# A change to a kernel

A Trainium2 kernel in Tile. Each change is traced through the code before it is run; then its result is given, and at the end why.

## The inputs

From the reference program:

~~~python
kernel_name = 'mk_gps_d1_gnn_r16_3d0857'
~~~

The reference program's inputs, by name, type and shape:

~~~text
x: float32 [3125, 256]
src: int32 [100000]
dst: int32 [100000]
edge_attr_3: float32 [100000, 3]
L0_gnn_W1: float32 [256, 259]
L0_gnn_b1: float32 [256]
L0_gnn_W2: float32 [256, 512]
L0_mix_Wq: float32 [4, 256, 256]
L0_mix_Wk: float32 [4, 256, 256]
L0_mix_Wv: float32 [4, 256, 256]
L0_mix_Wo: float32 [4, 256, 256]
L0_mix_bo: float32 [4, 256]
L0_mix_ln1_g: float32 [4, 256]
L0_mix_ln1_b: float32 [4, 256]
L0_mix_W1: float32 [4, 256, 1024]
L0_mix_b1: float32 [4, 1024]
L0_mix_W2: float32 [4, 1024, 256]
L0_mix_b2: float32 [4, 256]
L0_mix_ln2_g: float32 [4, 256]
L0_mix_ln2_b: float32 [4, 256]
L0_ffn_gate_w: float32 [256, 16]
L0_ffn_gate_b: float32 [16]
L0_ffn_w1: float32 [16, 256, 512]
L0_ffn_b1: float32 [16, 512]
L0_ffn_w2: float32 [16, 512, 256]
L0_ffn_b2: float32 [16, 256]
L0_ffn_gamma: float32 [256]
L0_ffn_beta: float32 [256]
~~~

## The kernel

This version passes the check below.

~~~python
from contextlib import ExitStack
import concourse.bass as bass
import concourse.tile as tile
from concourse import mybir
from concourse.masks import make_identity
from concourse._compat import with_exitstack
F32 = mybir.dt.float32
I32 = mybir.dt.int32
AF = mybir.ActivationFunctionType
ALU = mybir.AluOpType
AX = mybir.AxisListType
PSUM = bass.MemoryType.PSUM
DRAM = bass.MemoryType.DRAM
N = 3125
D = 256
P = 128
TP = 125
NT = N // TP
KC = D // P
NE = 100000
NCH = (NE + P - 1) // P
G = 8
NG = (NCH + G - 1) // G
NCP = NG * G
S = 4
SC = G // S
W = P // S
NS = NG * S
ROWS = 26 * P
DEPTH = 4
HEADS = 8
DH = D // HEADS
FF = 1024
NF = FF // P
BLOCKS = [range(0, 4), range(4, 8), range(8, 12), range(12, 16), range(16, 20), range(20, 23),
          range(23, NT)]
BT = 4
E = 16
K = 2
EF = 512
NEF = EF // P
ST = 2 * P
CAPT = (N + ST - 1) // ST
CAP = (CAPT + 1) * ST
NST = (K * N + E * (ST - 1)) // ST
GB = 5
EW = KC * EF + NEF * D + NEF + D
EPS = 1e-5
def rows_bcast(ap, parts):
    return bass.AP(tensor=ap.tensor, offset=ap.offset, ap=[[0, parts], [1, ap.shape[-1]]])
def groups(n, size):
    return [range(i, min(i + size, n)) for i in range(0, n, size)]
@with_exitstack
def gps_layer(ctx: ExitStack, tc: tile.TileContext, a, out):
    nc = tc.nc
    def cols(t0, n=1):
        return slice(t0 * TP, (t0 + n) * TP)
    consts = ctx.enter_context(tc.tile_pool(name="consts", bufs=1))
    ident = consts.tile([P, P], F32, name="ident")
    make_identity(nc, ident)
    xm = consts.tile([TP, NT, D], F32, name="xm")
    mv = consts.tile([TP, NT, 2], F32, name="mv")
    rstd = consts.tile([TP, NT], F32, name="rstd")
    eps = consts.tile([TP, 1], F32, name="eps")
    nc.vector.memset(eps, EPS)
    def stats(pool, src, t):
        st = pool.tile([TP, 6], F32, tag="bnst", name="bnst", bufs=3)
        nc.vector.bn_stats(st, src)
        nc.vector.bn_aggr(mv[:, t, :], st)
    def finish_stats(r):
        rs = slice(r[0], r[-1] + 1)
        nc.scalar.activation(rstd[:, rs], mv[:, rs, 1], AF.Ln, bias=eps)
        nc.scalar.activation(rstd[:, rs], rstd[:, rs], AF.Exp, scale=-0.5)
    def normalize(dst, src, t):
        nc.vector.tensor_scalar(dst, src, mv[:, t, 0:1], rstd[:, t:t + 1],
                                op0=ALU.subtract, op1=ALU.mult)
    with ExitStack() as ph:
        big = ph.enter_context(tc.tile_pool(name="big", bufs=1))
        wts = ph.enter_context(tc.tile_pool(name="wts", bufs=1))
        tmp = ph.enter_context(tc.tile_pool(name="tmp", bufs=1))
        edge = ph.enter_context(tc.tile_pool(name="edge", bufs=2))
        dram = ph.enter_context(tc.tile_pool(name="dram", bufs=1, space=DRAM))
        psum = ph.enter_context(tc.tile_pool(name="psum", bufs=5, space=PSUM))
        ps_w = ph.enter_context(tc.tile_pool(name="ps_w", bufs=1, space=PSUM))
        ps_s = ph.enter_context(tc.tile_pool(name="ps_s", bufs=1, space=PSUM))
        def mm_tile(name):
            return psum.tile([P, 512], F32, tag="mm", name=name)
        def transposed(src, n, name):
            ps = mm_tile(name).rearrange("p (c m) -> p c m", c=KC)
            for c in range(KC):
                for i in range(n):
                    nc.tensor.transpose(ps[:, c, i * TP:(i + 1) * TP], src[:, i, c * P:(c + 1) * P],
                                        ident[:TP, :TP])
            return ps[:, :, :n * TP]
        qT = big.tile([P, KC, N], F32, name="qT")
        hNT = big.tile([P, KC, N + W], F32, name="hNT")
        lnp = consts.tile([P, DEPTH, 4, KC], F32, name="lnp")
        ffb = consts.tile([P, DEPTH, NF], F32, name="ffb")
        onesr = consts.tile([1, P], F32, name="onesr")
        nc.vector.memset(onesr, 1.0)
        bmask = consts.tile([P, P], F32, name="bmask")
        nc.vector.memset(bmask, 0.0)
        for h in range(P // DH):
            nc.vector.memset(bmask[h * DH:(h + 1) * DH, h * DH:(h + 1) * DH], 1.0)
        xh1s = [big.tile([TP, BT, D + 1], F32, name=f"xh1_{i}") for i in range(2)]
        for xh1 in xh1s:
            nc.vector.memset(xh1[:, :, D:], 1.0)
        msum = big.tile([P, KC, D + 1], F32, name="msum")
        kmax = [big.tile([P, KC], F32, name=f"kmax{i}") for i in range(2)]
        src_i = edge.tile([P, NCP], I32, name="src_i", bufs=1)
        dst_i = edge.tile([P, NCP], I32, tag="gat", name="dst_i", bufs=4)
        drel = edge.tile([P, NCP], F32, name="drel", bufs=1)
        slot = edge.tile([P, W], F32, name="slot", bufs=1)
        base_i = edge.tile([1, NS], I32, name="base_i", bufs=1)
        far_i = edge.tile([1, 1], I32, name="far_i", bufs=1)
        w1h = wts.tile([P, KC, D], F32, tag="wo", name="w1h")
        w1w = edge.tile([64, D], F32, name="w1w", bufs=1)
        b1 = tmp.tile([TP, D], F32, tag="b2", name="b1")
        proj = dram.tile([N, D], F32, name="proj")
        xnT_d = dram.tile([P, KC, N], F32, name="xnT_d")
        nc.gpsimd.memset(hNT, 0.0)
        xv = a["x"].rearrange("(t p) d -> p t d", p=TP)
        for r in BLOCKS:
            nc.sync.dma_start(xm[:, r[0]:r[-1] + 1, :], xv[:, r[0]:r[-1] + 1, :])
        nc.sync.dma_start(w1h, a["gnn_W1h"].rearrange("(c p) n -> p c n", p=P))
        for b in range(2):
            nc.sync.dma_start(w1w[b * 32:b * 32 + 3, :], a["gnn_W1w"])
        nc.sync.dma_start(b1, rows_bcast(a["gnn_b1"], TP))
        nc.sync.dma_start(src_i, a["src_c"])
        nc.sync.dma_start(dst_i, a["dst_c"])
        nc.sync.dma_start(lnp, a["mix_ln"])
        nc.sync.dma_start(ffb, a["mix_b1"])
        wt = {}
        def load(l, *names):
            for k in names:
                rows, n = a["mix_" + k].shape[1:]
                wt[k] = wts.tile([P, rows // P, n], F32, tag=k.lower(), name="w" + k.lower())
                nc.sync.dma_start(wt[k], a["mix_" + k][l].rearrange("(c p) n -> p c n", p=P))
        load(0, "Wk", "Wq", "Wv")
        nc.gpsimd.iota(slot, pattern=[[1, W]], base=0, channel_multiplier=0,
                       allow_small_or_imprecise_dtypes=True)
        nc.vector.tensor_copy(drel, dst_i)
        strips = drel.rearrange("p (g j) -> p g j", j=SC)
        least = edge.tile([P, NS], F32, name="least", bufs=1)
        nc.vector.tensor_reduce(least, strips, axis=AX.X, op=ALU.min)
        lcol = edge.tile([P, 1], F32, name="lcol", bufs=1)
        for s0 in range(0, NS, NG):
            part = least[:, s0:s0 + NG]
            ps = mm_tile("least_ps")[:NG, :P]
            nc.tensor.transpose(ps, part, ident)
            nc.vector.tensor_reduce(lcol[:NG], ps, axis=AX.X, op=ALU.min)
            ps = mm_tile("base_ps")[:, :NG]
            nc.tensor.transpose(ps, lcol[:NG].to_broadcast([NG, P]), ident[:NG, :NG])
            nc.vector.tensor_copy(part, ps)
        nc.vector.tensor_copy(base_i, least[:1, :])
        nc.vector.tensor_tensor(strips, strips, least[:, :, None].to_broadcast([P, NS, SC]),
                                op=ALU.subtract)
        for p0, p1 in ((NE % P, 2 * (NE % P)), (2 * (NE % P), P)):
            nc.vector.memset(drel[p0:p1, NCH - 1:NCH], -1.0)
        nc.vector.memset(drel[:, NCH:], -1.0)
        most = edge.tile([P, 1], F32, name="most", bufs=1)
        nc.vector.tensor_reduce(most, drel, axis=AX.X, op=ALU.max)
        ps = mm_tile("most_ps")[:1, :P]
        nc.tensor.transpose(ps, most, ident)
        nc.vector.tensor_reduce(most[:1], ps, axis=AX.X, op=ALU.max)
        nc.vector.tensor_scalar(far_i, most[:1], float(W), None, op0=ALU.is_ge)
        for r in BLOCKS:
            for t in r:
                stats(tmp, xm[:, t, :], t)
            finish_stats(r)
            for t in r:
                normalize(xm[:, t, :], xm[:, t, :], t)
            xnT = tmp.tile([P, KC, BT * TP], F32, tag="hT", name="xnT", bufs=2)
            for q in groups(len(r), 2):
                t0, n, o = r[q[0]], len(q), q[0] * TP
                ps = transposed(xm[:, t0:t0 + n, :], n, "xnT_ps")
                nc.scalar.copy(xnT[:, :, o:o + n * TP], ps)
            nc.sync.dma_start(xnT_d[:, :, cols(r[0], len(r))], xnT[:, :, :len(r) * TP])
            for q in groups(len(r), 2):
                t0, n, o = r[q[0]], len(q), q[0]
                pp = mm_tile("proj_ps")[:TP].rearrange("p (i d) -> p i d", d=D)
                for i in range(n):
                    for c in range(KC):
                        nc.tensor.matmul(pp[:, i, :], xnT[:, c, cols(o + i)], w1h[:, c, :],
                                         start=(c == 0), stop=(c == KC - 1))
                pj = tmp.tile([TP, 2, D], F32, tag="pj", name="pj", bufs=2)
                nc.vector.tensor_add(pj[:, :n, :], pp[:, :n, :],
                                     b1[:, None, :].to_broadcast([TP, n, D]))
                nc.sync.dma_start(proj[t0 * TP:(t0 + n) * TP, :].rearrange("(i p) d -> p i d", p=TP),
                                  pj[:, :n, :])
        def load_half(q):
            gat = edge.tile([P, G // 2, D], F32, name="gat", bufs=4)
            ea = edge.tile([64, SC * P], F32, name="ea")
            for b in range(2):
                e0 = (2 * q + b) * SC * P
                nc.sync.dma_start(ea[b * 32:b * 32 + 3, :], a["eaT"][:, e0:e0 + SC * P])
            for j in range(G // 2):
                c = q * (G // 2) + j
                nc.gpsimd.indirect_dma_start(
                    out=gat[:, j, :], out_offset=None, in_=proj,
                    in_offset=bass.IndirectOffsetOnAxis(ap=src_i[:, c:c + 1], axis=0))
            return gat, ea
        bases = []
        NH = 2 * NG
        def edges():
            ahead = [load_half(0), load_half(1)]
            pq = hot = osb = prev = None
            for q in range(NH + 2):
                if osb is not None:
                    g = q // 2 - 1
                    pt = mm_tile("win_ps")[:, :KC * P].rearrange("p (c m) -> p c m", c=KC)
                    for c in range(KC):
                        nc.tensor.transpose(pt[:, c, :], osb[:, c * P:(c + 1) * P], ident)
                    for s in range(S):
                        win = hNT[:, :, bass.ds(bases[g * S + s], W)]
                        nc.vector.tensor_add(win, win, pt[:, :, s * W:(s + 1) * W])
                    osb = None
                if prev is not None:
                    g, h = divmod(q - 1, 2)
                    if h == 0:
                        pq = ps_s.tile([P, D], F32, name="pq")
                        hot = edge.tile([P, G, W], F32, name="hot")
                        nc.vector.tensor_tensor(hot, slot[:, None, :].to_broadcast([P, G, W]),
                                                drel[:, g * G:(g + 1) * G, None].to_broadcast([P, G, W]),
                                                op=ALU.is_equal)
                    for i in range(SC):
                        for b in range(2):
                            s = 2 * h + b
                            nc.tensor.matmul(pq[s * W:(s + 1) * W, :], hot[:, s * SC + i, :],
                                             prev[:, b * SC + i, :], start=(i == 0), stop=(i == SC - 1))
                    if h == 1:
                        osb = edge.tile([P, D], F32, name="osb")
                        nc.scalar.copy(osb, pq)
                    prev = None
                if q < NH:
                    if q % 4 == 0:
                        s0 = q * S // 2
                        bases.extend(nc.values_load_multi_w_load_instructions(
                            base_i[:, s0:min(s0 + 2 * S, NS)], engines=[mybir.EngineType.DVE], min_val=0,
                            max_val=N - 1, skip_runtime_bounds_check_because="a dst is a node")[1])
                    gat, ea = ahead.pop(0)
                    if q + 2 < NH:
                        ahead.append(load_half(q + 2))
                    pw = ps_w.tile([P, 2, SC, D], F32, name="pw")
                    for i in range(SC):
                        for b in range(2):
                            nc.tensor.matmul(pw[:, b, i, :], ea[b * 32:b * 32 + 3, i * P:(i + 1) * P],
                                             w1w[b * 32:b * 32 + 3, :], start=True, stop=True)
                    for b in range(2):
                        msg = gat[:, b * SC:(b + 1) * SC, :]
                        nc.vector.tensor_add(msg, msg, pw[:, b])
                        nc.scalar.activation(msg, msg, AF.Relu)
                    prev = gat
                yield
        scale = float(DH) ** -0.25
        NB = len(BLOCKS)
        edge_steps = edges()
        total = NT * (DEPTH * (4 * D + 2 * TP * KC + 2 * P * KC + 2 * (D + 1) + 2 * D) + DEPTH *
                      (2 * D + P * KC + 2 * NF * TP + NF * D))
        credit = 0.0
        def worked(columns):
            nonlocal credit
            credit += columns * (NH + 2) / total
            while credit >= 1.0:
                credit -= 1.0
                next(edge_steps, None)
        def affine(dst, ps, l, which):
            nc.scalar.activation(dst[:, 0, :], ps[:, 0, :], AF.Identity,
                                 scale=lnp[:, l, which, 0:1], bias=lnp[:, l, which + 1, 0:1])
            nc.vector.tensor_scalar(dst[:, 1, :], ps[:, 1, :], lnp[:, l, which, 1:2],
                                    lnp[:, l, which + 1, 1:2], op0=ALU.mult, op1=ALU.add)
        def pairs(b):
            r = BLOCKS[b]
            return [(r[q[0]], q[0], len(q)) for q in groups(len(r), 2)]
        st = {}
        def stage_stats(b):
            for t in BLOCKS[b]:
                stats(tmp, xm[:, t, :], t)
        def stage_ln1(b):
            r = BLOCKS[b]
            finish_stats(r)
            xh1 = xh1s[b % 2]
            for i, t in enumerate(r):
                normalize(xh1[:, i, :D], xm[:, t, :], t)
        def stage_t1(l, b):
            hT = tmp.tile([P, KC, BT * TP], F32, tag="hT", name="hT", bufs=2)
            st["hT", b] = hT
            for t0, o, n in pairs(b):
                ps = transposed(xh1s[b % 2][:, o:o + n, :D], n, "hT_ps")
                affine(hT[:, :, cols(o, n)], ps, l, 0)
                worked(n * KC * P)
        def stage_k(l, b):
            hT, m = st["hT", b], len(BLOCKS[b]) * TP
            old, new = kmax[(b + 1) % 2], kmax[b % 2]
            here = new if b == 0 else tmp.tile([P, KC], F32, name="here", bufs=2)
            pss = []
            for c in range(KC):
                ps = mm_tile("k_ps")[:, :m]
                for h in range(KC):
                    nc.tensor.matmul(ps, wt["Wk"][:, h, c * P:(c + 1) * P], hT[:, h, :m],
                                     start=(h == 0), stop=(h == KC - 1))
                nc.vector.tensor_reduce(here[:, c:c + 1], ps, axis=AX.X, op=ALU.max)
                pss.append(ps)
            if b > 0:
                nc.vector.tensor_max(new, here, old)
                alpha = tmp.tile([P, KC], F32, name="alpha", bufs=2)
                st["alpha", b] = alpha
                nc.vector.tensor_sub(alpha, old, new)
                nc.scalar.activation(alpha, alpha, AF.Exp, scale=scale)
            neg = tmp.tile([P, KC], F32, name="neg", bufs=2)
            nc.vector.tensor_scalar(neg, new, -scale, None, op0=ALU.mult)
            ekT = tmp.tile([P, KC, BT * TP], F32, name="ekT")
            st["ekT", b] = ekT
            for c in range(KC):
                nc.scalar.activation(ekT[:, c, :m], pss[c], AF.Exp, scale=scale, bias=neg[:, c:c + 1])
            worked(2 * KC * m)
        def stage_q(l, b):
            hT = st["hT", b]
            qs = tmp.tile([TP, BT, D], F32, name="qs")
            st["qs", b] = qs
            for t0, o, n in pairs(b):
                ps = mm_tile("q_ps")[:TP].rearrange("p (i d) -> p i d", d=D)
                for i in range(n):
                    for c in range(KC):
                        nc.tensor.matmul(ps[:, i, :], hT[:, c, cols(o + i)], wt["Wq"][:, c, :],
                                         start=(c == 0), stop=(c == KC - 1))
                qv = ps[:, :n, :].rearrange("p i (h d) -> p (i h) d", d=DH)
                qf = qs[:, o:o + n, :].rearrange("p i (h d) -> p (i h) d", d=DH)
                qm = tmp.tile([TP, 2 * HEADS], F32, name="qm", bufs=2)[:, :n * HEADS]
                qr = tmp.tile([TP, 2 * HEADS], F32, name="qr", bufs=2)[:, :n * HEADS]
                nc.vector.tensor_reduce(qm, qv, axis=AX.X, op=ALU.max)
                nc.vector.tensor_sub(qf, qv, qm[:, :, None].to_broadcast([TP, n * HEADS, DH]))
                nc.scalar.activation(qs[:, o:o + n, :], qs[:, o:o + n, :], AF.Exp, scale=scale)
                nc.vector.tensor_reduce(qr, qf, axis=AX.X, op=ALU.add)
                nc.vector.reciprocal(qr, qr)
                nc.vector.tensor_mul(qf, qf, qr[:, :, None].to_broadcast([TP, n * HEADS, DH]))
                worked(n * KC * D)
        def stage_ek(l, b):
            ekT, r = st["ekT", b], BLOCKS[b]
            ek = tmp.tile([TP, BT, D], F32, name="ek")
            st["ek", b] = ek
            for t0, o, n in pairs(b):
                ps = mm_tile("ek_ps")[:TP].rearrange("p (i d) -> p i d", d=D)
                for i in range(n):
                    for c in range(KC):
                        nc.tensor.transpose(ps[:, i, c * P:(c + 1) * P], ekT[:, c, cols(o + i)], ident)
                nc.scalar.copy(ek[:, o:o + n, :], ps[:, :n, :])
                worked(n * KC * P)
        def stage_qT(l, b):
            for t0, o, n in pairs(b):
                ps = transposed(st["qs", b][:, o:o + n, :], n, "qT_ps")
                nc.scalar.copy(qT[:, :, cols(t0, n)], ps)
                worked(n * KC * P)
        def stage_m(l, b):
            n = len(BLOCKS[b])
            for c in range(KC):
                ps = mm_tile("m_ps")[:, :D + 1]
                for i in range(n):
                    nc.tensor.matmul(ps, st["ek", b][:, i, c * P:(c + 1) * P], xh1s[b % 2][:, i, :],
                                     start=(i == 0), stop=(i == n - 1))
                if b == 0:
                    nc.vector.tensor_copy(msum[:, c, :], ps)
                else:
                    nc.vector.scalar_tensor_tensor(msum[:, c, :], msum[:, c, :],
                                                   st["alpha", b][:, c:c + 1], ps,
                                                   op0=ALU.mult, op1=ALU.add)
            worked(n * KC * (D + 1))
        def context(l):
            nonlocal mo
            bo = tmp.tile([P, D], F32, name="bo")
            nc.sync.dma_start(bo, rows_bcast(a["mix_bo"][l], P))
            mean = tmp.tile([P, KC, D], F32, name="mean")
            ksr = tmp.tile([P, KC], F32, name="ksr")
            nc.vector.reciprocal(ksr, msum[:, :, D])
            for c in range(KC):
                nc.vector.tensor_scalar(mean[:, c, :], msum[:, c, :D], ksr[:, c:c + 1], None, op0=ALU.mult)
            worked(NT * D)
            ps = mm_tile("meanT_ps").rearrange("p (h m) -> p h m", h=KC)
            for h in range(KC):
                for c in range(KC):
                    nc.tensor.transpose(ps[:, h, c * P:(c + 1) * P], mean[:, c, h * P:(h + 1) * P], ident)
            meanT = tmp.tile([P, KC, D], F32, name="meanT")
            affine(meanT, ps, l, 0)
            worked(NT * D / 2)
            ps = mm_tile("ctx_ps")[:, :D].rearrange("p (c m) -> p c m", c=KC)
            for c in range(KC):
                for h in range(KC):
                    nc.tensor.matmul(ps[:, c, :], wt["Wv"][:, h, c * P:(c + 1) * P],
                                     meanT[:, h, c * P:(c + 1) * P],
                                     start=(h == 0), stop=(h == KC - 1))
            ctxT = tmp.tile([P, KC, P], F32, name="ctxT")
            nc.vector.tensor_mul(ctxT, ps, bmask[:, None, :].to_broadcast([P, KC, P]))
            worked(NT * D / 2)
            ps = mm_tile("mo_ps").rearrange("p (c d) -> p c d", c=KC)
            mo = tmp.tile([P, KC, D], F32, name="mo")
            for c in range(KC):
                nc.tensor.matmul(ps[:, c, :], ctxT[:, c, :], wt["Wo"][:, c, :], start=True, stop=True)
            nc.vector.scalar_tensor_tensor(mo, bo[:, None, :].to_broadcast([P, KC, D]), 1.0 / HEADS, ps,
                                           op0=ALU.mult, op1=ALU.add)
        def stage_y(l, b):
            for t0, o, n in pairs(b):
                ps = mm_tile("y_ps")[:TP].rearrange("p (i d) -> p i d", d=D)
                for i in range(n):
                    for c in range(KC):
                        nc.tensor.matmul(ps[:, i, :], qT[:, c, cols(t0 + i)], mo[:, c, :],
                                         start=(c == 0), stop=(c == KC - 1))
                xs = xm[:, t0:t0 + n, :]
                nc.vector.tensor_add(xs, xs, ps[:, :n, :])
                for t in range(t0, t0 + n):
                    stats(tmp, xm[:, t, :], t)
                worked(n * KC * D)
        def stage_ln2(b):
            r = BLOCKS[b]
            finish_stats(r)
            xh = tmp.tile([TP, BT, D], F32, name="xh")
            st["xh", b] = xh
            for i, t in enumerate(r):
                normalize(xh[:, i, :], xm[:, t, :], t)
            xs = xm[:, r[0]:r[-1] + 1, :]
            nc.gpsimd.tensor_add(xs, xs, b2[:, None, :].to_broadcast([TP, len(r), D]))
        def stage_t2(l, b):
            h2T = tmp.tile([P, KC, BT * TP], F32, name="h2T")
            st["h2T", b] = h2T
            for t0, o, n in pairs(b):
                ps = transposed(st["xh", b][:, o:o + n, :], n, "h2T_ps")
                affine(h2T[:, :, cols(o, n)], ps, l, 2)
                worked(n * KC * P)
        def stage_f1(l, b):
            m = len(BLOCKS[b]) * TP
            gT = tmp.tile([P, NF, BT * TP], F32, name="gT")
            st["gT", b] = gT
            for f in range(NF):
                ps = mm_tile("f1_ps")[:, :m]
                for c in range(KC):
                    nc.tensor.matmul(ps, wt["W1"][:, c, f * P:(f + 1) * P], st["h2T", b][:, c, :m],
                                     start=(c == 0), stop=(c == KC - 1))
                nc.scalar.activation(gT[:, f, :m], ps, AF.Gelu, bias=ffb[:, l, f:f + 1])
                worked(KC * m)
        def stage_f2(l, b):
            for t0, o, n in pairs(b):
                ps = mm_tile("f2_ps")[:TP].rearrange("p (i d) -> p i d", d=D)
                for i in range(n):
                    for f in range(NF):
                        nc.tensor.matmul(ps[:, i, :], st["gT", b][:, f, cols(o + i)], wt["W2"][:, f, :],
                                         start=(f == 0), stop=(f == NF - 1))
                    worked(NF * D)
                xs = xm[:, t0:t0 + n, :]
                nc.vector.tensor_add(xs, xs, ps[:, :n, :])
        mo = b2 = None
        with tc.manual_schedule(engines={mybir.EngineType.PE, mybir.EngineType.Activation}):
            for b in range(NB + 1):
                if b < NB:
                    stage_stats(b)
                    stage_ln1(b)
                    stage_t1(0, b)
                if b > 0:
                    stage_ek(0, b - 1)
                    stage_qT(0, b - 1)
                if b < NB:
                    stage_k(0, b)
                    stage_q(0, b)
                if b > 0:
                    stage_m(0, b - 1)
            for l in range(DEPTH):
                more = l + 1 < DEPTH
                load(l, "Wo", "W1", "W2")
                b2 = tmp.tile([TP, D], F32, name="b2")
                nc.sync.dma_start(b2, rows_bcast(a["mix_b2"][l], TP))
                context(l)
                if more:
                    load(l + 1, "Wk", "Wq", "Wv")
                stage_y(l, 0)
                stage_ln2(0)
                stage_t2(l, 0)
                for b in range(NB):
                    stage_f1(l, b)
                    if more and b > 1:
                        stage_ek(l + 1, b - 2)
                        stage_qT(l + 1, b - 2)
                    if b + 1 < NB:
                        stage_y(l, b + 1)
                    if more and b > 1:
                        stage_m(l + 1, b - 2)
                    if more and b > 0:
                        stage_t1(l + 1, b - 1)
                    if b + 1 < NB:
                        stage_ln2(b + 1)
                    stage_f2(l, b)
                    if more:
                        stage_stats(b)
                    if more and b > 0:
                        stage_k(l + 1, b - 1)
                    if b + 1 < NB:
                        stage_t2(l, b + 1)
                    if more and b > 0:
                        stage_q(l + 1, b - 1)
                    if more:
                        stage_ln1(b)
                if more:
                    stage_ek(l + 1, NB - 2)
                    stage_qT(l + 1, NB - 2)
                    stage_t1(l + 1, NB - 1)
                    stage_m(l + 1, NB - 2)
                    stage_k(l + 1, NB - 1)
                    stage_q(l + 1, NB - 1)
                    stage_ek(l + 1, NB - 1)
                    stage_qT(l + 1, NB - 1)
                    stage_m(l + 1, NB - 1)
            for _ in edge_steps:
                pass
        def any_order():
            table = dram.tile([ROWS, D], F32, name="table")
            before = edge.tile([P, P], F32, tag="least", name="before", bufs=1)
            spare = edge.tile([P, 1], F32, name="spare", bufs=1)
            nc.vector.memset(before, 1.0)
            nc.gpsimd.affine_select(out=before, in_=before, compare_op=ALU.is_gt, fill=0.0, base=0,
                                    pattern=[[-1, P]], channel_multiplier=1)
            nc.gpsimd.iota(spare, pattern=[[0, 1]], base=N, channel_multiplier=1,
                           allow_small_or_imprecise_dtypes=True)
            nc.vector.memset(hNT, 0.0)
            for k in range(ROWS // P):
                nc.sync.dma_start(table[k * P:(k + 1) * P, :], hNT[:, 0, :D])
            def chunk(e0, n):
                si = edge.tile([P, 1], I32, name="si")
                di = edge.tile([P, 1], I32, name="di")
                df = edge.tile([P, 1], F32, name="df")
                cnt = edge.tile([P, 1], F32, name="cnt")
                tgt = edge.tile([P, 1], F32, name="tgt")
                idx = edge.tile([P, 1], I32, name="idx")
                drow = edge.tile([1, P], I32, name="drow", bufs=1)
                ea = edge.tile([64, SC * P], F32, name="ea")
                same = edge.tile([P, 2, P], F32, tag="hot", name="same")
                gat = edge.tile([P, G // 2, D], F32, name="gat", bufs=4)
                osb = edge.tile([P, D], F32, name="osb")
                ds = bass.ds(e0, n)
                nc.sync.dma_start(si[:n], a["src"][ds].rearrange("(p o) -> p o", o=1))
                nc.sync.dma_start(di[:n], a["dst"][ds].rearrange("(p o) -> p o", o=1))
                nc.sync.dma_start(drow[:1, :n], a["dst"][ds].rearrange("(o p) -> o p", o=1))
                nc.sync.dma_start(ea[:3, :n], a["eaT"][:, ds])
                nc.gpsimd.indirect_dma_start(
                    out=gat[:n, 0, :], out_offset=None, in_=proj,
                    in_offset=bass.IndirectOffsetOnAxis(ap=si[:n], axis=0))
                nc.vector.tensor_copy(df[:n], di[:n])
                nc.vector.tensor_copy(gat[:1, 1, :n], drow[:1, :n])
                ps = mm_tile("row_ps")
                nc.tensor.matmul(ps[:n, :n], onesr[:1, :n], gat[:1, 1, :n], start=True, stop=True)
                nc.vector.tensor_scalar(same[:n, 0, :n], ps[:n, :n], df[:n], None, op0=ALU.is_equal)
                nc.vector.scalar_tensor_tensor(same[:n, 1, :n], same[:n, 0, :n], 1.0, before[:n, :n],
                                               op0=ALU.mult, op1=ALU.mult, accum_out=cnt[:n])
                nc.vector.tensor_scalar(tgt[:n], df[:n], -1.0, spare[:n], op0=ALU.mult, op1=ALU.add)
                nc.vector.scalar_tensor_tensor(tgt[:n], cnt[:n], 0.0, tgt[:n], op0=ALU.is_gt, op1=ALU.mult)
                nc.vector.tensor_add(idx[:n], tgt[:n], df[:n])
                pw = ps_w.tile([P, 2, SC, D], F32, name="pw")
                nc.tensor.matmul(pw[:n, 0, 0, :], ea[:3, :n], w1w[:3], start=True, stop=True)
                nc.vector.tensor_add(gat[:n, 0, :], gat[:n, 0, :], pw[:n, 0, 0, :])
                nc.scalar.activation(gat[:n, 0, :], gat[:n, 0, :], AF.Relu)
                nc.tensor.matmul(pw[:n, 1, 0, :], same[:n, 0, :n], gat[:n, 0, :], start=True, stop=True)
                nc.scalar.copy(osb[:n, :], pw[:n, 1, 0, :])
                nc.gpsimd.indirect_dma_start(
                    out=table, out_offset=bass.IndirectOffsetOnAxis(ap=idx[:n], axis=0),
                    in_=osb[:n, :], in_offset=None, compute_op=ALU.add)
            with tc.For_i(0, NE - NE % P, P) as e0:
                chunk(e0, P)
            chunk(NE - NE % P, NE % P)
            for t in range(NT):
                gat = edge.tile([P, G // 2, D], F32, name="gat", bufs=4)
                nc.sync.dma_start(gat[:TP, :1, :], table[t * TP:(t + 1) * TP, None, :])
                nc.vector.tensor_copy(hNT[:, :, cols(t)], transposed(gat[:TP, :1, :], 1, "tab_ps"))
        far = nc.values_load(far_i, min_val=0, max_val=1,
                             skip_runtime_bounds_check_because="the result of a comparison")
        with tc.If(far > 0):
            any_order()
        w2g = wts.tile([P, 2 * KC, D], F32, tag="w1", name="w2g")
        nc.sync.dma_start(w2g, a["gnn_W2"].rearrange("(c p) n -> p c n", p=P))
        for r in BLOCKS:
            xnT = tmp.tile([P, KC, BT * TP], F32, tag="hT", name="xnT", bufs=2)
            nc.sync.dma_start(xnT[:, :, :len(r) * TP], xnT_d[:, :, cols(r[0], len(r))])
            xr = tmp.tile([TP, BT, D], F32, tag="ek", name="xr")
            nc.sync.dma_start(xr[:, :len(r), :], xv[:, r[0]:r[-1] + 1, :])
            xs = xm[:, r[0]:r[-1] + 1, :]
            nc.gpsimd.tensor_add(xs, xs, xr[:, :len(r), :])
            hl = tmp.tile([TP, BT, D], F32, tag="qs", name="hl")
            ss = tmp.tile([TP, BT], F32, name="ss", bufs=2)
            for q in groups(len(r), 2):
                t0, n, o = r[q[0]], len(q), q[0]
                ps = mm_tile("h_ps")[:TP].rearrange("p (i d) -> p i d", d=D)
                for i in range(n):
                    for c in range(KC):
                        nc.tensor.matmul(ps[:, i, :], xnT[:, c, cols(o + i)], w2g[:, c, :],
                                         start=(c == 0), stop=False)
                    for c in range(KC):
                        nc.tensor.matmul(ps[:, i, :], hNT[:, c, cols(t0 + i)], w2g[:, KC + c, :],
                                         start=False, stop=(c == KC - 1))
                nc.scalar.activation(hl[:, o:o + n, :], ps[:, :n, :], AF.Relu)
                for i in range(o, o + n):
                    sq = tmp.tile([TP, D], F32, tag="pj", name="sq", bufs=2)
                    nc.vector.scalar_tensor_tensor(sq, hl[:, i, :], 1.0, hl[:, i, :], op0=ALU.mult,
                                                   op1=ALU.mult, accum_out=ss[:, i:i + 1])
            ss = ss[:, :len(r)]
            nc.vector.tensor_scalar(ss, ss, 1e-24, None, op0=ALU.max)
            nc.scalar.activation(ss, ss, AF.Ln)
            nc.scalar.activation(ss, ss, AF.Exp, scale=-0.5)
            for i, t in enumerate(r):
                nc.vector.scalar_tensor_tensor(xm[:, t, :], hl[:, i, :], ss[:, i:i + 1], xm[:, t, :],
                                               op0=ALU.mult, op1=ALU.add)
                stats(tmp, xm[:, t, :], t)
    with ExitStack() as ph:
        big = ph.enter_context(tc.tile_pool(name="big2", bufs=1))
        wts = ph.enter_context(tc.tile_pool(name="wts2", bufs=3))
        tmp = ph.enter_context(tc.tile_pool(name="tmp2", bufs=2))
        dram = ph.enter_context(tc.tile_pool(name="dram2", bufs=1, space=DRAM))
        ps_f = ph.enter_context(tc.tile_pool(name="ps_f", bufs=4, space=PSUM))
        psum = ph.enter_context(tc.tile_pool(name="psum2", bufs=4, space=PSUM))
        def mm_tile(name):
            return psum.tile([P, 512], F32, tag="mm", name=name)
        def transposed(src, n, name):
            ps = mm_tile(name).rearrange("p (c m) -> p c m", c=KC)
            for c in range(KC):
                for i in range(n):
                    nc.tensor.transpose(ps[:, c, i * TP:(i + 1) * TP], src[:, i, c * P:(c + 1) * P],
                                        ident[:TP, :TP])
            return ps[:, :, :n * TP]
        acc = big.tile([TP, NT, D], F32, name="acc")
        gw = big.tile([P, KC, E], F32, name="gw")
        gb = big.tile([TP, E], F32, name="gb")
        gamma = big.tile([TP, D], F32, name="gamma")
        beta = big.tile([TP, D], F32, name="beta")
        nc.sync.dma_start(gw, a["ffn_gate_w"].rearrange("(c p) n -> p c n", p=P))
        nc.sync.dma_start(gb, rows_bcast(a["ffn_gate_b"], TP))
        nc.sync.dma_start(gamma, rows_bcast(a["ffn_gamma"], TP))
        nc.sync.dma_start(beta, rows_bcast(a["ffn_beta"], TP))
        nodes = dram.tile([E * CAP, D], F32, name="nodes")
        outs = dram.tile([NST * ST, D], F32, name="outs")
        eid = big.tile([TP, E], F32, name="eid")
        nc.gpsimd.iota(eid, pattern=[[1, E]], base=0, channel_multiplier=0,
                       allow_small_or_imprecise_dtypes=True)
        earlier = big.tile([TP, TP], F32, name="earlier")
        nc.vector.memset(earlier, 1.0)
        nc.gpsimd.affine_select(out=earlier, in_=earlier, compare_op=ALU.is_gt, fill=0.0, base=0,
                                pattern=[[1, TP]], channel_multiplier=-1)
        every = big.tile([TP, TP], F32, name="every")
        nc.vector.memset(every, 1.0)
        lps = ps_f.tile([P, 512], F32, tag="fm", name="l_ps")[:TP, :NT * E].rearrange(
            "p (t e) -> p t e", e=E)
        finish_stats(range(NT))
        for g, r in enumerate(groups(NT, 2)):
            t0, n = r[0], len(r)
            for t in r:
                normalize(acc[:, t, :], xm[:, t, :], t)
            xs = xm[:, t0:t0 + n, :]
            nc.gpsimd.tensor_add(xs, xs, beta[:, None, :].to_broadcast([TP, n, D]))
            ps = transposed(acc[:, t0:t0 + n, :], n, "yT_ps")
            yT = tmp.tile([P, KC, 2 * TP], F32, name="yT")
            if g % 2:
                nc.vector.tensor_copy(yT[:, :, :n * TP], ps)
            else:
                nc.scalar.copy(yT[:, :, :n * TP], ps)
            for i, t in enumerate(r):
                for c in range(KC):
                    nc.tensor.matmul(lps[:, t, :], yT[:, c, i * TP:(i + 1) * TP], gw[:, c, :],
                                     start=(c == 0), stop=(c == KC - 1))
        lg = big.tile([TP, NT, E], F32, name="lg")
        top = big.tile([TP, NT, 8], F32, name="top")
        which = big.tile([TP, NT, 8], mybir.dt.uint32, name="which")
        whichf = big.tile([TP, NT, K], F32, name="whichf")
        hot = big.tile([TP, NT * K, E], F32, name="hot")
        sel = big.tile([TP, NT, E], F32, name="sel")
        run = big.tile([TP, NT + 1, E], F32, name="run")
        pos = big.tile([TP, NT, E], F32, name="pos")
        gate = big.tile([TP, NT, K], F32, name="gate")
        gsum = big.tile([TP, NT], F32, name="gsum")
        at_f = big.tile([TP, NT * K], F32, name="at_f")
        at = big.tile([TP, NT * K], I32, name="at")
        nc.vector.tensor_scalar(run[:, 0, :], eid, float(CAP), None, op0=ALU.mult)
        for r in groups(NT, GB):
            t0, n = r[0], len(r)
            tt, kk = slice(t0, t0 + n), slice(t0 * K, (t0 + n) * K)
            nc.vector.tensor_add(lg[:, tt, :], lps[:, tt, :], gb[:, None, :].to_broadcast([TP, n, E]))
            for t in r:
                nc.vector.max(top[:, t, :], lg[:, t, :])
                nc.vector.max_index(which[:, t, :], top[:, t, :], lg[:, t, :])
            nc.vector.tensor_copy(whichf[:, tt, :], which[:, tt, :K])
            wf = whichf[:, tt, :].rearrange("p t k -> p (t k)")
            nc.vector.tensor_tensor(hot[:, kk, :], eid[:, None, :].to_broadcast([TP, n * K, E]),
                                    wf[:, :, None].to_broadcast([TP, n * K, E]), op=ALU.is_equal)
            hk = hot[:, kk, :].rearrange("p (t k) e -> p t k e", k=K)
            nc.vector.tensor_add(sel[:, tt, :], hk[:, :, 0, :], hk[:, :, 1, :])
            ps = mm_tile("rank_ps")[:TP, :2 * GB * E].rearrange("p (b t e) -> p b t e", b=2, e=E)
            nc.tensor.matmul(ps[:, 0, :n, :], earlier, sel[:, tt, :], start=True, stop=True)
            nc.tensor.matmul(ps[:, 1, :n, :], every, sel[:, tt, :], start=True, stop=True)
            for i, t in enumerate(r):
                nc.vector.tensor_add(run[:, t + 1, :], run[:, t, :], ps[:, 1, i, :])
            nc.vector.tensor_add(pos[:, tt, :], run[:, tt, :], ps[:, 0, :n, :])
            mine = tmp.tile([TP, GB, K, E], F32, name="mine")
            nc.vector.tensor_mul(mine[:, :n], hk, pos[:, tt, None, :].to_broadcast([TP, n, K, E]))
            nc.vector.tensor_reduce(at_f[:, kk], mine[:, :n].rearrange("p t k e -> p (t k) e"),
                                    axis=AX.X, op=ALU.add)
            nc.vector.tensor_copy(at[:, kk], at_f[:, kk])
            for t in r:
                for k in range(K):
                    i = nc.gpsimd.indirect_dma_start(
                        out=nodes, out_offset=bass.IndirectOffsetOnAxis(
                            ap=at[:, t * K + k:t * K + k + 1], axis=0),
                        in_=acc[:, t, :], in_offset=None)
                    tc.declare_no_dep(i.ins, group="dispatch", reason="every slot has one node")
                    tc.add_to_no_dep_group("dispatch", i.ins)
            nc.vector.tensor_sub(gate[:, tt, 1], top[:, tt, 1], top[:, tt, 0])
            nc.scalar.activation(gate[:, tt, 1], gate[:, tt, 1], AF.Exp)
            nc.vector.tensor_scalar(gsum[:, tt], gate[:, tt, 1], 1.0, None, op0=ALU.add)
            nc.vector.reciprocal(gate[:, tt, 0], gsum[:, tt])
            nc.vector.tensor_mul(gate[:, tt, 1], gate[:, tt, 1], gate[:, tt, 0])
        cnt = big.tile([TP, E], F32, name="cnt")
        cnt_i = big.tile([TP, E], I32, name="cnt_i")
        upto = big.tile([TP, E], F32, name="upto")
        one = big.tile([TP, E], F32, name="one")
        shift = big.tile([TP, E], F32, name="shift")
        nc.vector.memset(one, 1.0)
        nc.vector.tensor_sub(cnt, run[:, NT, :], run[:, 0, :])
        nc.vector.tensor_scalar(cnt_i, cnt, float(ST - 1), None, op0=ALU.add)
        nc.vector.tensor_scalar(cnt_i, cnt_i, ST.bit_length() - 1, None, op0=ALU.logical_shift_right)
        nc.vector.tensor_copy(cnt, cnt_i)
        nc.vector.tensor_tensor_scan(upto, one, cnt, 0.0, op0=ALU.mult, op1=ALU.add)
        nc.vector.tensor_sub(shift, upto, cnt)
        nc.vector.scalar_tensor_tensor(shift, shift, float(ST), run[:, 0, :], op0=ALU.mult,
                                       op1=ALU.subtract)
        tid = big.tile([1, NST], F32, name="tid")
        done = big.tile([1, NST, E], F32, name="done")
        tile_e = big.tile([1, NST], F32, name="tile_e")
        tile_r = big.tile([1, NST], F32, name="tile_r")
        tile_i = big.tile([1, 2, NST], I32, name="tile_i")
        nc.gpsimd.iota(tid, pattern=[[1, NST]], base=0, channel_multiplier=0,
                       allow_small_or_imprecise_dtypes=True)
        nc.vector.tensor_tensor(done, upto[:1, None, :].to_broadcast([1, NST, E]),
                                tid[:, :, None].to_broadcast([1, NST, E]), op=ALU.is_le)
        nc.vector.tensor_reduce(tile_e, done, axis=AX.X, op=ALU.add)
        nc.vector.tensor_scalar(tile_e, tile_e, float(E - 1), None, op0=ALU.min)
        nc.vector.tensor_mul(done, done, cnt[:1, None, :].to_broadcast([1, NST, E]))
        nc.vector.tensor_reduce(tile_r, done, axis=AX.X, op=ALU.add)
        nc.vector.tensor_sub(tile_r, tid, tile_r)
        nc.vector.tensor_scalar(tile_r, tile_r, float(CAPT - 1), float(ST), op0=ALU.min, op1=ALU.mult)
        nc.vector.scalar_tensor_tensor(tile_r, tile_e, float(CAP), tile_r, op0=ALU.mult, op1=ALU.add)
        nc.vector.tensor_scalar(tid, tid, upto[:1, E - 1:E], None, op0=ALU.is_lt)
        nc.vector.tensor_mul(tile_r, tile_r, tid)
        nc.vector.tensor_copy(tile_i[:, 0, :], tile_e)
        nc.vector.tensor_copy(tile_i[:, 1, :], tile_r)
        mine = big.tile([TP, NT * K, E], F32, name="mine2")
        back_f = big.tile([TP, NT * K], F32, name="back_f")
        back = big.tile([TP, NT * K], I32, name="back")
        nc.vector.tensor_mul(mine, hot, shift[:, None, :].to_broadcast([TP, NT * K, E]))
        nc.vector.tensor_reduce(back_f, mine, axis=AX.X, op=ALU.add)
        nc.vector.tensor_add(back, back_f, at_f)
        SP = [mybir.EngineType.SP]
        end_i = big.tile([1, E], I32, name="end_i")
        zero = big.tile([P, 2, D], F32, name="zero")
        nc.gpsimd.memset(zero, 0.0)
        nc.vector.tensor_copy(end_i, run[:1, NT, :])
        for e0 in range(0, E, 8):
            ends = nc.values_load_multi_w_load_instructions(
                end_i[:, e0:e0 + 8], engines=SP, min_val=0, max_val=(E - 1) * CAP + N,
                skip_runtime_bounds_check_because="an expert has N nodes at most")[1]
            for end in ends:
                i = nc.sync.dma_start(
                    nodes[bass.ds(end, ST), :].rearrange("(i p) d -> p i d", p=P), zero)
                tc.declare_no_dep(i.ins, group="dispatch", reason="past the rows that have a node")
                tc.add_to_no_dep_group("dispatch", i.ins)
        which_e, first = [], []
        def load_tile(i):
            if i % 8 == 0:
                ii = slice(i, min(i + 8, NST))
                which_e.extend(nc.values_load_multi_w_load_instructions(
                    tile_i[:, 0, ii], engines=SP, min_val=0, max_val=E - 1,
                    skip_runtime_bounds_check_because="cut off above at E - 1")[1])
                first.extend(nc.values_load_multi_w_load_instructions(
                    tile_i[:, 1, ii], engines=SP, min_val=0, max_val=E * CAP - ST,
                    skip_runtime_bounds_check_because="its parts are cut off above")[1])
            ew = wts.tile([P, EW], F32, name="ew")
            yg = wts.tile([P, 2, D], F32, name="yg")
            nc.sync.dma_start(yg, nodes[bass.ds(first[i], ST), :].rearrange("(i p) d -> p i d", p=P))
            nc.sync.dma_start(ew, a["ffn_w"][bass.ds(which_e[i], 1), :, :].rearrange(
                "o p n -> p (o n)"))
            return ew, yg
        ahead = [load_tile(0), load_tile(1)]
        for i in range(NST):
            ew, yg = ahead.pop(0)
            if i + 2 < NST:
                ahead.append(load_tile(i + 2))
            ew1 = ew[:, :KC * EF].rearrange("p (c n) -> p c n", c=KC)
            ew2 = ew[:, KC * EF:KC * EF + NEF * D].rearrange("p (f n) -> p f n", f=NEF)
            eb1 = ew[:, EW - D - NEF:EW - D]
            eb2 = ew[:, EW - D:]
            ps = mm_tile("ygT_ps").rearrange("p (c m) -> p c m", c=KC)
            for c in range(KC):
                for h in range(2):
                    nc.tensor.transpose(ps[:, c, h * P:(h + 1) * P], yg[:, h, c * P:(c + 1) * P], ident)
            ygT = tmp.tile([P, KC, ST], F32, name="ygT")
            nc.scalar.copy(ygT, ps)
            hs = tmp.tile([P, NEF, ST], F32, name="hs")
            for f0 in range(0, NEF, 2):
                ps = ps_f.tile([P, 512], F32, tag="fm", name="e1_ps").rearrange("p (f m) -> p f m", f=2)
                for f in (f0, f0 + 1):
                    for c in range(KC):
                        nc.tensor.matmul(ps[:, f - f0, :], ew1[:, c, f * P:(f + 1) * P], ygT[:, c, :],
                                         start=(c == 0), stop=(c == KC - 1))
                nc.vector.tensor_scalar(hs[:, f0, :], ps[:, 0, :], eb1[:, f0:f0 + 1], 0.0,
                                        op0=ALU.add, op1=ALU.max)
                nc.scalar.activation(hs[:, f0 + 1, :], ps[:, 1, :], AF.Relu,
                                     bias=eb1[:, f0 + 1:f0 + 2])
            ps = mm_tile("e2_ps").rearrange("p (h d) -> p h d", d=D)
            for h in range(2):
                for f in range(NEF):
                    nc.tensor.matmul(ps[:, h, :], hs[:, f, h * P:(h + 1) * P], ew2[:, f, :],
                                     start=(f == 0), stop=(f == NEF - 1))
            o = tmp.tile([P, 2, D], F32, name="o", bufs=3)
            nc.vector.tensor_add(o, ps, eb2[:, None, :].to_broadcast([P, 2, D]))
            nc.scalar.dma_start(outs[i * ST:(i + 1) * ST, :].rearrange("(i p) d -> p i d", p=P), o)
        for t in range(NT):
            for k in range(K):
                og = tmp.tile([TP, D], F32, name="og", bufs=6)
                nc.gpsimd.indirect_dma_start(
                    out=og, out_offset=None, in_=outs,
                    in_offset=bass.IndirectOffsetOnAxis(ap=back[:, t * K + k:t * K + k + 1], axis=0))
                nc.vector.scalar_tensor_tensor(acc[:, t, :], og, gate[:, t, k:k + 1], acc[:, t, :],
                                               op0=ALU.mult, op1=ALU.add)
            stats(tmp, acc[:, t, :], t)
        ov = out.rearrange("(t p) d -> p t d", p=TP)
        for r in groups(NT, 5):
            t0, n = r[0], len(r)
            tt = slice(t0, t0 + n)
            finish_stats(r)
            for t in r:
                normalize(acc[:, t, :], acc[:, t, :], t)
            ys = acc[:, tt, :]
            nc.vector.tensor_mul(ys, ys, gamma[:, None, :].to_broadcast([TP, n, D]))
            nc.gpsimd.tensor_add(ys, ys, xm[:, tt, :])
            nc.sync.dma_start(ov[:, tt, :], ys)
def device_arrays(inputs):
    import numpy as np
    i = {k: np.asarray(v) for k, v in inputs.items()}
    fill = NCP * P - NE
    def chunked(v):
        return np.concatenate([v, np.repeat(v[-1:], fill)]).reshape(NCP, P).T
    def per_partition(v):
        w = v.reshape(*v.shape[:-1], -1, P)
        return np.moveaxis(w, -1, 0)
    d = {"x": i["x"], "eaT": np.pad(i["edge_attr_3"].T, ((0, 0), (0, fill))), "src": i["src"], "dst": i["dst"]}
    d["src_c"], d["dst_c"] = chunked(i["src"]), chunked(i["dst"])
    w1 = i["L0_gnn_W1"]
    d["gnn_W1h"], d["gnn_W1w"] = w1[:, :D].T, w1[:, D:].T
    d["gnn_b1"] = i["L0_gnn_b1"]
    d["gnn_W2"] = i["L0_gnn_W2"].T
    m = {k[7:]: v for k, v in i.items() if k.startswith("L0_mix_")}
    d["mix_ln"] = per_partition(np.stack([m["ln1_g"], m["ln1_b"], m["ln2_g"], m["ln2_b"]], 1))
    d["mix_b1"] = per_partition(m["b1"])
    for k in ("Wk", "Wq", "Wv", "Wo", "bo", "W1", "W2", "b2"):
        d["mix_" + k] = m[k]
    f = {k[7:]: v for k, v in i.items() if k.startswith("L0_ffn_")}
    for k in ("gate_w", "gate_b", "gamma", "beta"):
        d["ffn_" + k] = f[k]
    def by_partition(w):
        return np.moveaxis(w.reshape(E, -1, P, w.shape[-1]), 2, 1).reshape(E, P, -1)
    d["ffn_w"] = np.concatenate([by_partition(f["w1"]), by_partition(f["w2"]),
                                 np.moveaxis(f["b1"].reshape(E, NEF, P), 2, 1),
                                 np.broadcast_to(f["b2"][:, None, :], (E, P, D))], -1)
    return {k: np.ascontiguousarray(v) for k, v in d.items()}
def kernel(**inputs):
    import concourse.bacc as bacc
    from concourse.bass_utils import run_bass_kernel_spmd
    nc = bacc.Bacc("TRN2", target_bir_lowering=False, num_devices=1)
    arrays = device_arrays(inputs)
    aps = {k: nc.dram_tensor(k, v.shape, mybir.dt.from_np(v.dtype), kind="ExternalInput").ap()
           for k, v in arrays.items()}
    out = nc.dram_tensor("out", (N, D), F32, kind="ExternalOutput").ap()
    with tile.TileContext(nc) as tc:
        gps_layer(tc, aps, out)
    r = run_bass_kernel_spmd(nc, [arrays], core_ids=[0])
    return r.results[0]["out"]
~~~

## The check

Each version is built for the chip and then run in the instruction-level simulator with its race detector on. The run must end, and the outputs must be finite and agree with the reference within bounds. A version can fail by a data race, a semaphore race, a deadlock, NaN or inf, wrong values, a read of memory that it has not written, or a refusal by the build. The simulator fills memory that was never written with NaN and refuses most reads of bytes that still belong to an earlier tile. Tile gives a tile its slot at its first write; tiles of one tag take their slots in the order in which the code first writes them, while other ready work may be reordered; a deadlock over slots is found when the kernel is built.

## Change 1, to the kernel above

~~~diff
--- before.py
+++ after.py
@@ -61,16 +61,24 @@
     xm = consts.tile([TP, NT, D], F32, name="xm")
     mv = consts.tile([TP, NT, 2], F32, name="mv")
     rstd = consts.tile([TP, NT], F32, name="rstd")
-    eps = consts.tile([TP, 1], F32, name="eps")
-    nc.vector.memset(eps, EPS)
     def stats(pool, src, t):
         st = pool.tile([TP, 6], F32, tag="bnst", name="bnst", bufs=3)
         nc.vector.bn_stats(st, src)
         nc.vector.bn_aggr(mv[:, t, :], st)
+    rs_v = consts.tile([TP, NT], F32, name="rs_v")
+    rs_u = consts.tile([TP, NT], F32, name="rs_u")
+    def rsqrt(dst, v, u):
+        nc.vector.tensor_scalar(u.bitcast(I32), v.bitcast(I32), 1, None, op0=ALU.logical_shift_right)
+        nc.vector.tensor_scalar(dst.bitcast(I32), u.bitcast(I32), -1.0, float(0x5f3759df),
+                                op0=ALU.mult, op1=ALU.add)
+        for _ in range(3):
+            nc.vector.scalar_tensor_tensor(u, v, -0.5, dst, op0=ALU.mult, op1=ALU.mult)
+            nc.vector.tensor_mul(u, u, dst)
+            nc.vector.scalar_tensor_tensor(dst, u, 1.5, dst, op0=ALU.add, op1=ALU.mult)
     def finish_stats(r):
         rs = slice(r[0], r[-1] + 1)
-        nc.scalar.activation(rstd[:, rs], mv[:, rs, 1], AF.Ln, bias=eps)
-        nc.scalar.activation(rstd[:, rs], rstd[:, rs], AF.Exp, scale=-0.5)
+        nc.vector.tensor_scalar(rs_v[:, rs], mv[:, rs, 1], EPS, None, op0=ALU.add)
+        rsqrt(rstd[:, rs], rs_v[:, rs], rs_u[:, rs])
     def normalize(dst, src, t):
         nc.vector.tensor_scalar(dst, src, mv[:, t, 0:1], rstd[:, t:t + 1],
                                 op0=ALU.subtract, op1=ALU.mult)
@@ -447,7 +455,7 @@
                 xs = xm[:, t0:t0 + n, :]
                 nc.vector.tensor_add(xs, xs, ps[:, :n, :])
         mo = b2 = None
-        with tc.manual_schedule(engines={mybir.EngineType.PE, mybir.EngineType.Activation}):
+        with tc.manual_schedule(engines={mybir.EngineType.PE, mybir.EngineType.Activation, mybir.EngineType.Pool}):
             for b in range(NB + 1):
                 if b < NB:
                     stage_stats(b)
@@ -597,9 +605,10 @@
                     nc.vector.scalar_tensor_tensor(sq, hl[:, i, :], 1.0, hl[:, i, :], op0=ALU.mult,
                                                    op1=ALU.mult, accum_out=ss[:, i:i + 1])
             ss = ss[:, :len(r)]
+            rn = tmp.tile([TP, 2, BT], F32, name="rn", bufs=2)[:, :, :len(r)]
             nc.vector.tensor_scalar(ss, ss, 1e-24, None, op0=ALU.max)
-            nc.scalar.activation(ss, ss, AF.Ln)
-            nc.scalar.activation(ss, ss, AF.Exp, scale=-0.5)
+            rsqrt(rn[:, 0, :], ss, rn[:, 1, :])
+            ss = rn[:, 0, :]
             for i, t in enumerate(r):
                 nc.vector.scalar_tensor_tensor(xm[:, t, :], hl[:, i, :], ss[:, i:i + 1], xm[:, t, :],
                                                op0=ALU.mult, op1=ALU.add)
~~~

### Trace

1. The diff, hunk by hunk.
 - Constants: tile `eps` and its memset go. New tiles `rs_v` and `rs_u` of [125, 25] F32 in `consts` (100 bytes per partition each), and a helper `rsqrt(dst, v, u)` of 2 + 3·3 = 11 Vector instructions.
 - `finish_stats`: two ScalarE activations on `rstd[:, rs]` become one Vector add into `rs_v` plus `rsqrt`.
 - `manual_schedule`: `Pool` joins PE and Activation. This touches the gathers into tag `gat` and the `nc.gpsimd.tensor_add` of `stage_ln2`.
 - Output part of the first phase: new tile `rn` [125, 2, 4] in `tmp`, bufs=2; `ss` is rebound to `rn[:, 0, :]`.

2. Names. `eps` was read only by `bias=eps` in the removed line of `finish_stats`. No other use is printed, and `EPS` stays as a Python float used as an immediate. `finish_stats` is called in both phases; `rs_v` and `rs_u` come from `consts`, which is entered on the outer `ctx`, so both live to the end. The name closes.

3. Does every byte read by `rsqrt` have a writer? For BLOCKS[0], `rs` = 0:4. `stats` wrote `mv[:, 0..3, :]`; `tensor_scalar(rs_v[:, 0:4], mv[:, 0:4, 1], EPS)` writes `rs_v`; the shift writes `rs_u[:, 0:4]` as I32; the next instruction writes `rstd[:, 0:4]`; only then does the loop read `v`, `dst`, `u`. A middle block, range(12, 16), uses 12:16 in all four tiles. The last, range(23, 25), uses 23:25. The second phase calls range(NT), 0:25, after the last `stats` of each t, and later groups of 5. The same slice is written and read each time.

4. Is the arithmetic right? Take v = 1.0, bits 0x3f800000 = 1065353216. The shift gives 532676608. The VectorE shift works on raw bits, as the Trainium skill's page on DVE scalar operands and raw-bit mode states, and the sign bit is 0 because variance + 1e-5 is positive. Next, 532676608·(-1) + 1597463007 = 1064786399, whose bits are about 0.966.
 The arithmetic there is fp32, and integers near 10^9 are exact only to 64 or 128. That is an error of at most some 128 units in a 23-bit mantissa, about 1.5e-5, in a seed that is already up to 3.5% off. The result stays below 2^31, so the conversion to int32 fits.

5. Newton: u = (v·-0.5)·y, then u = u·y = -0.5·v·y², then y = (u + 1.5)·y. That is y(1.5 - 0.5vy²), the right step. Errors go 3.5e-2, 1.8e-3, 5e-6, then fp32 rounding. The old route went through Ln and Exp tables, so the new value is at least as near. Expert choice downstream sees no larger perturbation than before.

6. Extreme input: `ss` is clamped to 1e-24. The seed is about 1e12; -0.5e-24·1e12 = -5e-13, times 1e12 = -0.5, and 1.5 - 0.5 = 1. No intermediate leaves the fp32 range. A zero row of `hl` still gives 0·1e12 = 0. A zero variance gives v = 1e-5 and about 316. No NaN or inf arises.

7. Operand legality. All operands are SBUF, 4-byte, starting at partition 0, and `bitcast(I32)` keeps 4-byte elements, so slice shapes do not change. A logical shift by a Python int on an I32 tile also occurs on `cnt_i`. `tensor_scalar` with I32 in and out and fp32 immediates is the ordinary converting path. In-place uses (`u` to `u`, `dst` to `dst`) have identical input and output patterns, so the two-port overlap hazard for shifted ranges does not arise.

8. Same-engine neighbours. The 11 instructions form a read-after-write chain on VectorE, and the skill's VectorE page warns that DRAIN does not make such a chain safe. Do waits exist? The tiles are Tile's, accesses are recorded per instruction, and it generates the semaphores, the pointer scalar `rstd[:, t:t+1]` in `normalize` included. A bitcast view names the same tensor bytes. Reuse of `rs_u` by another block hits other columns or is tracked write-after-read. That suspicion closes.

9. `rn`: `[:, :, :len(r)]` gives 4 columns, or 3 and 2 in the last two blocks. First write is `rn[:, 1, :]` by the shift, then `rn[:, 0, :]`. Old `ss` was filled by `accum_out=ss[:, i:i + 1]` for every i of the block. After rebinding, the final STT reads `ss[:, i:i+1]` with i < len(r). Two slots, each released after its block's last STT, and the release waits on nothing coded later.

10. Space. The new tiles take 200 bytes in `consts` and 64 in `tmp` before padding. Rough first-phase sum: consts 27.7 KB, big 60.6 KB, wts 24.6 KB, edge 33.7 KB, tmp 58.0 KB, about 204.6 KB against about 212,800 bytes. The margin is about 8 KB, so it fits.

11. Can Pool in code order deadlock? The Pool instructions inside the block are the 4 gathers per `load_half` and one `tensor_add` per `stage_ln2`. `gat` has 4 slots.
 First trip: `dst_i` holds one slot, `load_half(0)`, `(1)`, `(2)` take three. At q = 1, `load_half(3)` needs the slot of `dst_i`, whose only reader, `tensor_copy(drel, dst_i)`, is coded before.
 At q = 2, `load_half(4)` needs gat(0), whose last readers are the `pq` matmuls of step q = 1. Middle trip q = 100: gat(102) needs gat(98), read last in step 99. Last, q = 193: gat(195) needs gat(191), read in step 192. Always earlier in code.

12. What about `ea`, with only 2 slots? `load_half(q + 2)` writes a third `ea` in code before the matmuls that read ea(q). If that write sat in a fixed order on its engine, it would hold up everything coded after it there until those matmuls have read ea(q). It is `nc.sync.dma_start`, and SP is not among the manual engines. The gathers after it on Pool take `gat`, `src_i` and `proj`, not `ea`, so the Pool head never waits on the blocked `ea` load. PE reaches the `pw` matmuls of q with ea(q), whose slot was freed by step q - 2. No cycle.

13. The `tensor_add` in `stage_ln2` waits for the `normalize` reads of `xm` and for `b2`. `xh` has one slot, freed by `stage_t2` of the previous block, coded before this `stage_ln2`. `b2` of layer l + 1 waits for Pool adds of layer l, coded earlier; the first waits for the last reader of `b1`. `stage_f2` adds on VectorE afterwards, so the Pool add precedes it by the tracked dependency. Every Pool predecessor lies earlier in code.

14. Removed activations take two entries per `finish_stats` call out of the fixed Activation order; remaining entries keep their order, and the VectorE `rstd` chain depends only on work coded earlier. No wait was lost with them, since consumers now depend on the Vector writer.

15. Weighing: no certain fault appears. The riskiest new access is the Pool gather into `gat` under fixed order beside the two-slot `ea`; it is closed by `bufs=4` on `gat` and by `ea` being loaded through `nc.sync`. Residual doubt lies in builder acceptance of the int32 multiply-add. The forecast is a pass.

Verdict before the run: it passes the check (chance of passing: 88 in 100).

### Result

The version passed the check.

## Why change 1 passed

A near version was refused by the build:

~~~text
AssertionError: tensor_scalar on nc.gpsimd: op0=add and op1=pow must each be one of bypass, add, subtract, mult, max, min, is_equal, is_gt, is_ge, is_le, is_lt, the Pool engine's TENSOR_SCALAR op set (neuron-cc: NCC_IXCG966 "Instruction engine check failed (Pool)"; a bit-vector op pair is a Vector-engine-only form there, NCC_IBIR766). not_equal and the bit-vector ops run on nc.vector.tensor_scalar; divide, pow, mod and abs_max on neither engine's tensor_scalar
  line 869, in kernel: gps_layer(tc, aps, out)
  line 167, in gps_layer: finish_stats(r)
  line 70, in finish_stats: nc.gpsimd.tensor_scalar(rstd[:, rs], mv[:, rs, 1], EPS, -0.5, op0=ALU.add, op1=ALU.pow)
~~~

From that version to this one:

~~~diff
--- before.py
+++ after.py
@@ -66,7 +66,18 @@
         nc.vector.bn_stats(st, src)
         nc.vector.bn_aggr(mv[:, t, :], st)
+    rs_v = consts.tile([TP, NT], F32, name="rs_v")
+    rs_u = consts.tile([TP, NT], F32, name="rs_u")
+    def rsqrt(dst, v, u):
+        nc.vector.tensor_scalar(u.bitcast(I32), v.bitcast(I32), 1, None, op0=ALU.logical_shift_right)
+        nc.vector.tensor_scalar(dst.bitcast(I32), u.bitcast(I32), -1.0, float(0x5f3759df),
+                                op0=ALU.mult, op1=ALU.add)
+        for _ in range(3):
+            nc.vector.scalar_tensor_tensor(u, v, -0.5, dst, op0=ALU.mult, op1=ALU.mult)
+            nc.vector.tensor_mul(u, u, dst)
+            nc.vector.scalar_tensor_tensor(dst, u, 1.5, dst, op0=ALU.add, op1=ALU.mult)
     def finish_stats(r):
         rs = slice(r[0], r[-1] + 1)
-        nc.gpsimd.tensor_scalar(rstd[:, rs], mv[:, rs, 1], EPS, -0.5, op0=ALU.add, op1=ALU.pow)
+        nc.vector.tensor_scalar(rs_v[:, rs], mv[:, rs, 1], EPS, None, op0=ALU.add)
+        rsqrt(rstd[:, rs], rs_v[:, rs], rs_u[:, rs])
     def normalize(dst, src, t):
         nc.vector.tensor_scalar(dst, src, mv[:, t, 0:1], rstd[:, t:t + 1],
@@ -595,5 +606,8 @@
                                                    op1=ALU.mult, accum_out=ss[:, i:i + 1])
             ss = ss[:, :len(r)]
-            nc.gpsimd.tensor_scalar(ss, ss, 1e-24, -0.5, op0=ALU.max, op1=ALU.pow)
+            rn = tmp.tile([TP, 2, BT], F32, name="rn", bufs=2)[:, :, :len(r)]
+            nc.vector.tensor_scalar(ss, ss, 1e-24, None, op0=ALU.max)
+            rsqrt(rn[:, 0, :], ss, rn[:, 1, :])
+            ss = rn[:, 0, :]
             for i, t in enumerate(r):
                 nc.vector.scalar_tensor_tensor(xm[:, t, :], hl[:, i, :], ss[:, i:i + 1], xm[:, t, :],
~~~

The likeliest break is the new inverse square root in `finish_stats`. The near version had written it as one instruction, `nc.gpsimd.tensor_scalar(rstd[:, rs], mv[:, rs, 1], EPS, -0.5, op0=ALU.add, op1=ALU.pow)`, and the build stopped there. The message gives the rule: Pool's `tensor_scalar` takes only its listed set, and pow runs on neither engine's `tensor_scalar`. Moving the line to `nc.vector` unchanged would therefore not have been legal either (not run). The `ss` line with `op1=ALU.pow` breaks the same rule, though the build stopped before reaching it.

This version uses no pow. `rsqrt` is built from one logical shift, one multiply-add and three Newton rounds of multiplies and adds, all on `nc.vector`, where the message says the bit-vector ops run.

The values hold because the shift works on raw bits (skill page on DVE raw-bit mode). The fp32 rounding of the I32 multiply-add costs at most about 1.5e-5 in a seed already up to about 3.5% off. The rounds `dst, u, 1.5, dst` then bring it to fp32 rounding. `EPS` and the 1e-24 clamp keep `v` positive.

Adding Pool to `manual_schedule` is safe for slots: with `bufs=4` on `gat`, each gather needs a slot whose last reader is coded earlier. The simulator pass does not show chip behaviour.

The trace in hindsight. The forecast was right. Steps 4 to 7 decided it: the seed 1064786399, the shrinking Newton error, the bounded extremes and the operand check. Steps 11 and 12 close the Pool ordering risk; the trips at q = 2, 100 and 193 recount correctly. Step 8 rests on Tile tracking bitcast views, and step 5's claim that the result is at least as near as the Ln and Exp route was not computed. The pass settles the doubt in step 15 about the builder accepting the int32 multiply-add, and the fit that step 10 estimated.

To carry over. When an activation is replaced by arithmetic on another engine, check each op, not just the operands, against what that engine's instruction accepts. For a bit-trick seed, also check the integer step's fp32 rounding against what the Newton rounds remove.
